# A change to a kernel

A Trainium2 kernel in raw Bass. Each change is traced through the code before it is run; then its result is given, and at the end why.

## The inputs

From the reference program:

~~~python
kernel_name = 'mk_xattn_ffn_d2_seqx_r8_659a2a'
~~~

The reference program's inputs, by name, type and shape:

~~~text
x: float32 [16, 56, 256]
ctx_2048: float32 [16, 1500, 256]
L0_xattn_Wq: float32 [256, 256]
L0_xattn_bq: float32 [256]
L0_xattn_Wkv: float32 [256, 512]
L0_xattn_bkv: float32 [512]
L0_xattn_Wp: float32 [256, 256]
L0_xattn_bp: float32 [256]
L0_ffn_gate_w: float32 [256, 32]
L0_ffn_wg: float32 [32, 256, 96]
L0_ffn_wu: float32 [32, 256, 96]
L0_ffn_wd: float32 [32, 96, 256]
L0_ffn_sg: float32 [256, 192]
L0_ffn_su: float32 [256, 192]
L0_ffn_sd: float32 [192, 256]
L1_xattn_decay: float32 []
L1_xattn_W_in: float32 [256, 256]
L1_xattn_b_in: float32 [256]
L1_xattn_W_out: float32 [256, 256]
L1_xattn_b_out: float32 [256]
L1_xattn_gamma: float32 [256]
L1_xattn_beta: float32 [256]
L1_ffn_router_w: float32 [8, 256]
L1_ffn_w1: float32 [8, 352, 256]
L1_ffn_w2: float32 [8, 256, 176]
~~~

## The kernel

This version passes the check below. Parts that the changes do not touch are left out, as marked.

~~~python
import math
from contextlib import ExitStack
import concourse.bass as bass
from concourse import mybir
BATCH, SEQ, DIM = 16, 56, 256
TOK = BATCH * SEQ
LCTX = 1500
NKEY = BATCH * LCTX
HEADS, HDIM = 16, 16
P = 128
NC = DIM // P
TT = 2 * SEQ
NTT = TOK // TT
HALF = TOK // 2
TPH = HALF // TT
KT = 125
GEN = 4
# ... lines 18 to 20 left out
CT = 24
CK = CT * KT
NCH = NKEY // CK
QB = P
NQB = TOK // QB
# ... lines 26 to 30 left out
SROWS = 6
# ... lines 32 to 41 left out
WGROUP = 6
BANK = 512
ROUND = 12582912.0
HALFWORD = 8388608.0 + 25600.0
# ... lines 46 to 50 left out
def build(nc, t):
# ... lines 52 to 56 left out
    def semaphore(name):
        return stages[-1].enter_context(nc.semaphore(name))
# ... lines 59 to 64 left out
    def two(name):
        return [semaphore(f"{name}{u}") for u in range(2)]
# ... lines 67 to 73 left out
    def dve_done(ins):
        ins.then_inc(dve_wrote, 1)
        dve.wait_ge(dve_wrote, 1).then_inc(dve_wrote, -1)
# ... lines 77 to 128 left out
    class LayerNorm:
# ... lines 130 to 135 left out
        def on_dve(self):
# ... lines 137 to 142 left out
            dve.tensor_scalar(self.std[:, :], self.mv[:, :, 1], EPS, None, ALU.add).then_inc(self.var_ready, 1)
# ... lines 144 to 168 left out
    def queries():
# ... lines 170 to 176 left out
        scale = sbuf(st, "q_scale_sb", [TT, NTT * HEADS])
# ... lines 178 to 183 left out
        h_ready, h_turned, hT_ready, q_ready = (
            semaphore(n) for n in ("hq_ready", "hq_turned", "hTq_ready", "q_ready"))
# ... lines 186 to 216 left out
        def dve_program():
# ... lines 218 to 238 left out
            def part(i):
# ... lines 240 to 270 left out
    def keys_and_values():
# ... lines 272 to 299 left out
        def part(i, u):
# ... lines 301 to 313 left out
        def sp_program():
            def load_ctx(n, u):
                sp.dma_start(cx[u][:, :, :], ctxT[:, :, bass.ds(n * GK, GK)]).then_inc(cx_ld[u], 16)
            def step(n, g, s, load, more, before):
# ... lines 318 to 321 left out
                if u == 1:
                    sp.wait_ge(v_ready, 1).then_inc(v_ready, -1)
                    sp.dma_start(v_raw[:, bass.ds(g, 1), :, :].rearrange("h o p n -> p h (o n)"),
                                 kv[s // 2][:, HEADS:, :, :].rearrange("p h t d -> p h (t d)")).then_inc(v_out[s // 2], 16)
# ... lines 326 to 334 left out
        def pe_program():
            def project(u):
                pe.wait_ge(cx_ld[u], 16).then_inc(cx_ld[u], -16)
                for i in range(GEN):
                    pe.wait_ge(kv_bank_free, 1).then_inc(kv_bank_free, -1)
                    for c in range(NC):
                        last = pe.matmul(psk[:, i, :], cx[u][:, c, i * KT:(i + 1) * KT], wkv[:, c, :],
                                         start=(c == 0), stop=(c == NC - 1))
                    last.then_inc(kv_ready, 1)
            def turn(u):
# ... lines 345 to 351 left out
            def step(n, g, s, load, more, before):
# ... lines 353 to 355 left out
                if before:
                    turn(1 - u)
# ... lines 358 to 360 left out
            turn(1)
            pe.wait_ge(kv_bank_free, GEN).then_inc(kv_bank_free, -GEN)
            pe.wait_ge(rows_free, 1).then_inc(rows_free, -1)
        def dve_program():
            def step(n, g, s, load, more, before):
                u, b, lo = s % 2, s // 2, s % 2 * GEN
                if u == 0:
                    dve.wait_ge(v_out[b], 16).then_inc(v_out[b], -16)
                for i in range(GEN):
                    dve.wait_ge(kv_ready, 1).then_inc(kv_ready, -1)
                    last = dve.tensor_tensor(kv[b][:, :, lo + i, :], psk[:, i, :].rearrange("p (g d) -> p g d", d=HDIM),
                                             bkv[:, :].rearrange("p (g d) -> p g d", d=HDIM), ALU.add)
# ... lines 373 to 379 left out
                kg = kv[b][:, 0:HEADS, lo:lo + GEN, :].rearrange("p h t d -> p t h d")
                vg = kv[b][:, HEADS:, lo:lo + GEN, :].rearrange("p h t d -> p h d t")
# ... lines 382 to 385 left out
                dve.tensor_scalar(of_step(k_scale, n), by_tile, 1.0 / QMAX, TINY, ALU.mult, ALU.max)
                dve_done(dve.tensor_tensor(v_amax[:, :], v_amax[:, :], v_top[:, :], ALU.max))
                inv = k_inv[:, bass.ds(n * GEN, GEN), :]
                dve_done(dve.reciprocal(inv, of_step(k_scale, n)))
                k4 = scaled[u][:, :].rearrange("p (t h d) -> p t h d", t=GEN, d=HDIM)
                dve_done(dve.tensor_tensor(k4, kg, per_head(inv), ALU.mult))
                dve.wait_ge(parts_free, 1).then_inc(parts_free, -1)
                dve.tensor_scalar(parts[u][:, :, 0:DIM], scaled[u][:, :].rearrange("p (t n) -> p t n", t=GEN),
                                  ROUND, ROUND, ALU.add, ALU.subtract).then_inc(kr_ready, 1)
# ... lines 395 to 399 left out
        def pool_program():
            def step(n, g, s, load, more, before):
# ... lines 402 to 404 left out
                pool.tensor_tensor(q4, ints(u), per_head(of_step(k_scale, n)), ALU.mult).then_inc(kq_ready, 1)
                pool.wait_ge(high_ready, 1).then_inc(high_ready, -1)
                pool.tensor_tensor(r4, q4, part(0, u), ALU.subtract).then_inc(rest_ready, 1)
                pool.wait_ge(mid_ready, 1).then_inc(mid_ready, -1)
                pool.tensor_tensor(part(2, u), r4, part(1, u), ALU.subtract).then_inc(low_ready, 1)
            over_steps(pool, step)
        def act_program():
            def store_rows(n, u):
# ... lines 413 to 420 left out
                act.dma_start(k_rows.rearrange("(b p) n -> p b n", p=P)[:, :, bass.ds(n * GK, GK)],
                              rows[u][:, :, :]).then_inc(rows_out[u], 16)
            def step(n, g, s, load, more, before):
                u = s % 2
                act.wait_ge(kq_ready, 1).then_inc(kq_ready, -1)
                act.activation(part(0, u), by_head(kq[u]), ACT.Copy).then_inc(high_ready, 1)
                act.wait_ge(rest_ready, 1).then_inc(rest_ready, -1)
                act.activation(part(1, u), by_head(rest[u]), ACT.Copy).then_inc(mid_ready, 1)
# ... lines 429 to 447 left out
    LAST = (HEADS - 1) % (P // HDIM) * HDIM
    SPREAD = {(NCH - 2, 4): (0, 0), (NCH - 2, 12): (0, 1), (NCH - 1, 4): (1, 0), (NCH - 1, 12): (1, 1)}
    SLOTS = 8
    LAG = 5
    QUART = HALF // 2
    UNITS = NQB * NPIECE
    SCORES = NCH * UNITS
    EARLY = (1, 0, 1, 0, 1, 1, 0, 1, 1, 1, 1, 1)
    STEPS = NCH * CT
# ... lines 457 to 462 stand in the diff
        st = ExitStack()
        k1 = [sbuf(st, f"k1_{u}", [ROWS1 + MROWS, CK + P - KT], bf16) for u in range(2)]
        k2 = [sbuf(st, f"k2_{u}", [MROWS, CK + P - KT], bf16) for u in range(2)]
# ... lines 466 to 468 left out
        vt = [sbuf(st, f"vt{u}", [KT, CT, HDIM], f16) for u in range(2)]
# ... lines 470 to 473 left out
        e = [sbuf(st, f"e{i}", [P, 2, HALF]) for i in range(SLOTS)]
        r = [sbuf(st, f"r{i}", [KT, 2, HALF]) for i in range(SLOTS)]
        zeros = sbuf(st, "zeros", [KT, HALF], bf16)
        sq = sbuf(st, "sq", [QB, NQB, HEADS])
        unit_max = sbuf(st, "unit_max", [QB, NQB, NCH * NPIECE])
# ... lines 479 to 481 left out
        z = sbuf(st, "attn_z_sb", [HEADS - 1, 4, HALF])
# ... lines 483 to 486 left out
        head_sel = sbuf(st, "head_sel", [HEADS, DIM])
# ... lines 488 to 492 left out
        TB = HEADS * NKEY // KT // P
        t_parts = sbuf(s1st, "t_parts", [KT, PARTS, HEADS, NKEY // KT], bf16)
        t_rows_sb = sbuf(s1st, "t_rows_sb", [P, PARTS, TB, KT], bf16)
        s1st.close()
        keep = sbuf(st, "keep", [P, LCTX])
        ones_c = raw[:, :, :].rearrange("p a n -> p (a n)")[:, 0:LCTX]
        weight = sbuf(st, "weight", [P, LCTX])
        wsum = sbuf(st, "wsum", [P, 1])
        cb = [sbuf(st, f"cb{u}", [P, NC, LCTX]) for u in range(2)]
        prod = weight
        csum = sbuf(st, "csum", [P, NC])
        ctx_sum = sbuf(st, "ctx_sum", [P, NC, BATCH])
        w_in = sbuf(st, "w_in", [P, NC, DIM])
        w_out = sbuf(st, "w_out", [P, NC, DIM])
        b_in = sbuf(st, "b_in", [P, NC])
        b_out = sbuf(st, "b_out", [BATCH, DIM])
        mean = sbuf(st, "mean_state", [P, NC, BATCH])
# ... lines 510 to 512 left out
        psav = psum(st, "ps_av", [P, BANK])
        last_banks = (ps2[0], ps1[3], ps2[1], ps2[2])
        ps_t = [x[:, :].bitcast(bf16).rearrange("p (i k) -> p i k", k=P) for x in ps2]
        vr_ld, vr_free, v_all_ready, v_inv_ready, less_ready = (
            semaphore(n) for n in ("vr_ld", "vr_free", "v_all_ready", "v_inv_ready", "less_ready"))
        vt_ready, vs_ready, zt_ready = semaphore("vt_ready"), semaphore("vs_ready"), semaphore("zt_ready")
        t_ready, t_turned, t_copied, t_stored = (
            semaphore(n) for n in ("t_ready", "t_turned", "t_copied", "t_stored"))
        k1_ld, k1_free, k2_ld, k2_free, sk_ld, v_free, q1_ld, q1_free, q2_ld, q2_free, cb_ld, cb_free = (
            two(n) for n in ("k1_ld", "k1_free", "k2_ld", "k2_free", "sk_ld", "v_free",
                             "q1_ld", "q1_free", "q2_ld", "q2_free", "cb_ld", "cb_free"))
        e_wrote = semaphore("e_wrote")
        s2_ready, s1_ready, s1_free = (semaphore(n) for n in ("s2_ready", "s1_ready", "s1_free"))
        pair_ready = semaphore("pair_ready")
        z_landed, raw_landed, raw_free, wp_landed, wp_last_landed, bp_landed = (
            semaphore(n) for n in ("z_landed", "raw_landed", "raw_free", "wp_landed", "wp_last_landed", "bp_landed"))
        z_ready, z_spread, scales_turned, wp_ready, wp_scaled, heads_ready = (
# ... lines 530 to 536 stand in the diff
            semaphore(n) for n in ("sums_done", "av_ready", "av_kept", "av_stored"))
        bias_landed, w_landed, sq_landed = semaphore("bias_landed"), semaphore("w_landed"), semaphore("sq_landed")
        b_in_ready, x_sum_ready, mean_ready, proj_ready, summary_ready = (
            semaphore(n) for n in ("b_in_ready", "x_sum_ready", "mean_ready", "proj_ready", "summary_ready"))
        class Turn:
            def __init__(self):
                self.used, self.banks = 0, 4
            def next(self):
                self.used += 1
                return ps1[self.used % self.banks]
        def pieces(step, second, more):
# ... lines 548 to 552 left out
            lo = sum(EARLY[:step - MAIN])
            return [(True, n) for n in range(lo, lo + EARLY[step - MAIN])] if more else []
        def value_steps(j, second, more):
            few = [i for i in range(SLOTS + 7, CT) if len(pieces(j * CT + i, second, more)) < 2]
            return (few[0], few[-1]) if len(few) > 1 else (SLOTS + 7, CT - 2)
        def score_bank(i, g, both):
            return last_banks[(2 * i + g) % 4] if both else ps2[(2 * i + g) % 3]
        def over_chunks(chunk):
            for j in range(NCH):
                chunk(j, j % 2, j == 0, j == NCH - 1)
        def over_heads(head):
            head(0, None, None, 0, True)
            head(1, 0, None, 1, True)
            for h in range(2, HEADS):
                head(h, h - 1, h - 2, h % 2, h < HEADS - 1)
            head(None, HEADS - 1, HEADS - 2, 0, False)
        def sp_program():
            def load_queries(h, y):
                sp.wait_ge(q1_free[y], 1).then_inc(q1_free[y], -1)
                for i in range(PARTS):
                    lo = ROWS1 + i * HDIM
                    sp.dma_start(q1[y][lo:lo + HDIM, :], q_rows[bass.ds(h * QROWS, HDIM), :]).then_inc(q1_ld[y], 16)
            def load_scaled_queries(h, y):
                sp.wait_ge(q2_free[y], 1).then_inc(q2_free[y], -1)
                sp.dma_start(q2[y][SROWS:MROWS, :], q_rows[bass.ds(h * QROWS + HDIM, HROWS), :])\
                  .then_inc(q2_ld[y], 16)
            def load_first(h, j, u):
                sp.wait_ge(k1_free[u], 1).then_inc(k1_free[u], -1)
                sp.dma_start(k1[u][ROWS1:ROWS1 + HROWS, 0:CK],
                             k_rows[bass.ds(h * HROWS + DIM, HROWS), bass.ds(j * CK, CK)]).then_inc(k1_ld[u], 16)
            def load_second(h, j, u):
                sp.wait_ge(k2_free[u], 1).then_inc(k2_free[u], -1)
                for i in range(PARTS):
                    lo = SROWS + i * HDIM
                    sp.dma_start(k2[u][lo:lo + HDIM, 0:CK],
                                 k_rows[bass.ds(h * HDIM, HDIM), bass.ds(j * CK, CK)]).then_inc(k2_ld[u], 16)
                sp.dma_start(k2[u][0:SROWS, 0:CK],
                             t_rows[:, bass.ds(h * (NKEY // KT) + j * CT, CT), :].rearrange("r t k -> r (t k)"))\
                  .then_inc(k2_ld[u], 16)
                sp.dma_start(sk[u][:, :], k_scale[:, bass.ds(h, 1), bass.ds(j * CT, CT)]
                             .rearrange("p o t -> p (o t)")).then_inc(sk_ld[u], 16)
            def load_pair(h, j, u):
                sp.wait_ge(k1_free[u], 1).then_inc(k1_free[u], -1)
                for i in range(PARTS):
                    lo = ROWS1 + SROWS + i * HDIM
                    sp.dma_start(k1[u][lo:lo + HDIM, 0:CK],
                                 k_rows[bass.ds(h * HDIM, HDIM), bass.ds(j * CK, CK)]).then_inc(k1_ld[u], 16)
                sp.dma_start(k1[u][ROWS1:ROWS1 + SROWS, 0:CK],
                             t_rows[:, bass.ds(h * (NKEY // KT) + j * CT, CT), :].rearrange("r t k -> r (t k)"))\
                  .then_inc(k1_ld[u], 16)
            def load_paired_queries(h, y):
                sp.wait_ge(q1_free[y], 1).then_inc(q1_free[y], -1)
                sp.dma_start(q1[y][ROWS1 + SROWS:ROWS1 + MROWS, :], q_rows[bass.ds(h * QROWS + HDIM, HROWS), :])\
                  .then_inc(q1_ld[y], 16)
            def load_values(h, j):
                groups = CT // VGEN
                sp.wait_ge(vr_free, 1).then_inc(vr_free, -1)
                sp.dma_start(vr[:, :, :].rearrange("p (g t) d -> p g (t d)", t=VGEN),
                             v_raw[bass.ds(h, 1), bass.ds(j * groups, groups), :, :].rearrange("h g p n -> p (h g) n"))\
                  .then_inc(vr_ld, 16)
            def load_context(b, u):
                sp.wait_ge(cb_free[u], 1).then_inc(cb_free[u], -1)
                sp.dma_start(cb[u][:, :, :], ctxT[:, :, bass.ds(b * LCTX, LCTX)]).then_inc(cb_ld[u], 16)
            def load_summary_weights():
                with nc.allow_non_contiguous_dma(reason="a bias as columns, once"):
                    sp.dma_start(b_in[:, :], t["L1_xattn_b_in"].rearrange("(c p) -> p c", p=P)).then_inc(bias_landed, 16)
                sp.dma_start(b_out[:, :], bcast(t["L1_xattn_b_out"], BATCH)).then_inc(bias_landed, 16)
# ... lines 620 to 626 left out
            def load_kept_sums():
                sp.wait_ge(av_stored, 128)
                sp.dma_start(z[:, :, :], attn_z[:, 0:HEADS - 1, :].rearrange("g h n -> h g n")).then_inc(z_landed, 16)
# ... lines 630 to 632 left out
            def store_sums(h):
                sp.wait_ge(av_kept, 1).then_inc(av_kept, -1)
                for c in range(4):
                    sp.dma_start(attn_sums[c // 2, c % 2, bass.ds(h * HDIM, HDIM), :],
                                 av[c * QUAD:c * QUAD + HDIM, :]).then_inc(av_stored, 16)
                    sp.dma_start(attn_z[c, bass.ds(h, 1), :], av[c * QUAD + HDIM:c * QUAD + WIDE, :])\
                      .then_inc(av_stored, 16)
            def head(h1, h2, finished, y, more):
                def chunk(j, u, head_start, last):
                    if h1 is not None:
                        load_first(h1, j, u)
                        if head_start:
                            load_queries(h1, y)
                    if h2 is not None:
                        load_values(h2, j)
                        load_second(h2, j, u)
                    if h1 is None:
                        if head_start:
                            load_paired_queries(h2, y)
                        load_pair(h2, j, u)
                    if h1 is not None and j == 1:
                        load_scaled_queries(h1, y)
                    if finished is not None and j == 2:
                        store_sums(finished)
                    if h1 is None and j == 4:
                        load_kept_sums()
                    if h1 is None:
                        load_context(j * 2, 0)
                        load_context(j * 2 + 1, 1)
                        if head_start:
                            load_summary_weights()
                if h2 is not None and finished is None:
                    sp.wait_ge(t_stored, 16 * SROWS).then_inc(t_stored, -16 * SROWS)
                over_chunks(chunk)
# ... lines 667 to 672 left out
            for g in range(2):
                sp.dma_start(wp_last[g * QUAD:g * QUAD + HDIM, :], wp[LAST:P, NC - 1, :]).then_inc(wp_last_landed, 16)
            for u in range(2):
                sp.wait_ge(q1_free[u], 1).then_inc(q1_free[u], -1)
                sp.wait_ge(q2_free[u], 1).then_inc(q2_free[u], -1)
                sp.wait_ge(k1_free[u], 1).then_inc(k1_free[u], -1)
                sp.wait_ge(k2_free[u], 1).then_inc(k2_free[u], -1)
# ... lines 680 to 689 stand in the diff
                        pe.sem_inc(q2_free[y], 1)
            def score(i, g, u, y):
                pe.matmul(score_bank(i, g, False)[:, 0:HALF], k2[u][:, i * KT:i * KT + P],
# ... lines 693 to 699 stand in the diff
                        pe.sem_inc(q1_free[y], 1)
            def score_pair(i, u, y):
                rows = slice(ROWS1, ROWS1 + MROWS)
                pe.matmul(score_bank(i, 0, True)[:, 0:HALF], k2[u][:, i * KT:i * KT + P], q2[1 - y][:, 0:HALF],
# ... lines 704 to 706 left out
            def piece(n, y):
                j, at, b = n // UNITS, n % UNITS // NQB, n % NQB
                u = j % 2
                ps = turn.next()
                rows = slice(ROWS1, ROWS1 + HROWS)
                if n == 0:
                    pe.wait_ge(q1_ld[y], 48).then_inc(q1_ld[y], -48)
                if n % UNITS == 0:
                    pe.wait_ge(k1_ld[u], 16).then_inc(k1_ld[u], -16)
# ... lines 716 to 735 stand in the diff
                        last = pe.matmul(psav[c:c + WIDE, lo:hi], zt[u][0:ONES_ROW + 1, i + s, :],
                                         e[(i + s) % SLOTS][0:ONES_ROW + 1, g, lo:hi],
                                         start=False, stop=False, skip_group_check=True, tile_position=(0, c))
                if head_end:
                    pe_done(last)
                    pe.sem_inc(e_free, 2)
                    pe.sem_inc(sums_done, 1)
                elif part == 1:
                    last.then_inc(e_free, 2)
# ... lines 745 to 747 left out
            def clear_sums():
                for g in range(4):
                    pe.matmul(psav[g * QUAD:(g + 1) * QUAD, 0:HALF], zeros[:, 0:QUAD], zeros[:, :],
                              start=True, stop=True, tile_position=(0, g * QUAD))
            def shift_rows(places):
                pe.wait_ge(shift_ready, 1).then_inc(shift_ready, -1)
                for lo in (0, 4):
                    ps = turn.next()
                    pe.wait_ge(s1_free, 1).then_inc(s1_free, -1)
                    for at in places:
                        for b in range(lo, min(lo + 4, NQB)):
                            last = pe.matmul(ps[at:at + SROWS, (b - lo) * QB:(b - lo + 1) * QB], shift_parts[:, b, :],
                                             ident_b[:, :], start=True, stop=True, tile_position=(0, at))
                    last.then_inc(shift_turned, 1)
            def turn_t_rows(n):
# ... lines 763 to 766 left out
                for i in range(8):
                    part, b = divmod(n * 8 + i, TB)
                    flat = t_parts[:, part, :, :].rearrange("p h t -> p (h t)")
                    last = pe.transpose(ps_t[n % 3][:, i, 0:KT], flat[:, b::TB], ident_b[0:KT, 0:KT])
                last.then_inc(t_turned, 1)
            def sum_values(u, half):
                pe.wait_ge(vt_ready, 1).then_inc(vt_ready, -1)
                flat = vt[u][:, :, :].rearrange("p t d -> p (t d)")
                ps = turn.next()
# ... lines 776 to 778 left out
            def turn_scales():
                ps = turn.next()
                pe.wait_ge(s1_free, 1).then_inc(s1_free, -1)
                for c in range(NC):
                    last = pe.matmul(ps[:, c:c + 1], v_scale[0:1, c * P:(c + 1) * P], one[:, :], start=True, stop=True)
                last.then_inc(scales_turned, 1)
            def spread_z(c, g):
                rows = P if c == 0 else LAST
                ps = turn.next()
                if (c, g) == (0, 0):
                    pe.wait_ge(z_ready, 1).then_inc(z_ready, -1)
                pe.wait_ge(s1_free, 1).then_inc(s1_free, -1)
                pe.matmul(ps[0:rows, 0:HALF], head_sel[0:HEADS - 1, c * P:c * P + rows], z[:, g, :],
                          start=True, stop=True).then_inc(z_spread, 1)
            def project(tiles):
                for i in tiles:
# ... lines 795 to 797 left out
                    for c in range(NC):
# ... lines 799 to 801 left out
            def project_last():
                pe.wait_ge(fold_ready, 1).then_inc(fold_ready, -1)
                pe.wait_ge(av_ready, 1).then_inc(av_ready, -1)
                for weights, ps, ready in ((fold_z, ps2[0], z_folded), (fold, ps2[1], av_folded)):
                    for g in range(2):
                        last = pe.matmul(ps[g * QUAD:g * QUAD + HDIM, 0:HALF], weights[:, g, :], av[:, :],
# ... lines 808 to 819 left out
            def head(h1, h2, finished, y, more):
                first, second = h1 is not None, h2 is not None
                def step_sums(i, u, head_start):
                    at = i - LAG - (1 - i % 2)
                    if not second:
                        return
                    if head_start and i == LAG:
                        if finished is not None:
# ... lines 828 to 836 stand in the diff
                        pe.wait_ge(q2_ld[1 - y], 16).then_inc(q2_ld[1 - y], -16)
                        pe.wait_ge(q2_ready, 1).then_inc(q2_ready, -1)
                    if second:
                        pe.wait_ge(k2_ld[u], 64).then_inc(k2_ld[u], -64)
                    if not first:
                        pe.wait_ge(k1_ld[u], 64).then_inc(k1_ld[u], -64)
                    for i in range(CT) if not first else ():
                        if i < 2 and head_start:
                            for w, g in (((CT - 2, 1),), ((CT - 1, 0), (CT - 1, 1)))[i]:
                                exponentials(w, g, 1 - u, y, True)
# ... lines 847 to 850 left out
                        if (j, i) == (NCH - 2, 0):
# ... lines 852 to 854 left out
                        step_sums(i, u, head_start)
                        if i in summed:
                            sum_values(1 - u, summed.index(i))
                    for i in range(CT) if first else ():
# ... lines 859 to 861 left out
                        for g in range(2):
                            if second:
                                w = i - 1 - (g == 0)
                                if w >= 0:
                                    exponentials(w, 1 - g, u, 1 - y, last)
                                elif not head_start:
                                    exponentials(w + CT, 1 - g, 1 - u, 1 - y, False)
                                elif finished is not None:
                                    exponentials(w + CT, 1 - g, 1 - u, y, True)
                                score(i, g, u, 1 - y)
                            if g == 0:
                                step_sums(i, u, head_start)
                                if i in summed:
                                    sum_values(1 - u, summed.index(i))
# ... lines 876 to 883 left out
                if not first:
                    pe.wait_ge(s1_free, 4).then_inc(s1_free, -1)
                    turn.banks = 3
                    pe.wait_ge(q1_ld[y], 16).then_inc(q1_ld[y], -16)
                over_chunks(chunk)
# ... lines 889 to 892 left out
            def last_exponentials(i):
                for g in range(2):
                    paired_exponentials(i, g, 1, 0, True)
            pe.wait_ge(w_landed, 32).then_inc(w_landed, -32)
            pe.wait_ge(b_in_ready, 1).then_inc(b_in_ready, -1)
            pe.wait_ge(s1_free, 3).then_inc(s1_free, -3)
            for m in range(NC):
                for c in range(NC):
                    last = pe.matmul(ps1[0][:, m * BATCH:(m + 1) * BATCH], w_in[:, c, m * P:(m + 1) * P], ctx_sum[:, c, :],
# ... lines 902 to 908 stand in the diff
                                 start=(c == 0), stop=(c == NC - 1))
            last.then_inc(proj_ready, 1)
# ... lines 911 to 922 stand in the diff
                if i == 0:
                    act.wait_ge(sk_ld[u], 16).then_inc(sk_ld[u], -16)
                if i % 2 == 0:
                    act.wait_ge(e_free, 2).then_inc(e_free, -2)
                    if v_used and i == SLOTS - 2:
                        act.sem_inc(v_free[1 - u], 1)
                for g in range(2):
                    ready = pair_ready if both and g == 1 else s2_ready
                    act.wait_ge(ready, 1).then_inc(ready, -1)
                    act.activation(e[i % SLOTS][0:KT, g, :], score_bank(i, g, both)[0:KT, 0:HALF], ACT.Exp,
                                   scale=sk[u][:, i:i + 1]).then_inc(e_wrote, 1)
            def copy_t_rows(n):
                act.wait_ge(t_turned, 1).then_inc(t_turned, -1)
                part, b = divmod(n * 8, TB)
                act.activation(t_rows_sb[:, part, b:b + 8, :], ps_t[n % 3][:, :, 0:KT], ACT.Copy).then_inc(t_wrote, 1)
                act.wait_ge(t_wrote, 1).then_inc(t_wrote, -1)
                act.sem_inc(t_copied, 1)
                if b == TB - 8:
                    for r in ((0, 1, 2), (3, 4), (5,))[part]:
                        act.dma_start(t_rows[r].rearrange("(q b) k -> q b k", b=TB), t_rows_sb[:, part, :, :])\
                           .then_inc(t_stored, 16)
            def copy_sums():
                act.wait_ge(sums_done, 1).then_inc(sums_done, -1)
                act.wait_ge(av_stored, 128).then_inc(av_stored, -128)
                act.activation(av[:, :], psav[:, 0:HALF], ACT.Copy).then_inc(av_ready, 1)
            def head(h1, h2, finished, y, more):
                def chunk(j, u, head_start, last):
                    if h2 is None:
                        return
                    for i in range(CT):
                        scores(i, u, not head_start or finished is not None, h1 is None)
                        if head_start and finished is not None and i == LAG - 2:
                            copy_sums()
# ... lines 956 to 958 left out
                over_chunks(chunk)
# ... lines 960 to 964 left out
            act.wait_ge(e_free, SLOTS).then_inc(e_free, -SLOTS)
            act.wait_ge(v_free[0], 1).then_inc(v_free[0], -1)
        def dve_program():
            turn = Turn()
            def piece(n, y):
                j, at, b = n // UNITS, n % UNITS // NQB, n % NQB
                ps = turn.next()
                dve.wait_ge(s1_ready, 1).then_inc(s1_ready, -1)
                top = dve.tensor_reduce(unit_max[:, b, j * NPIECE + at:j * NPIECE + at + 1], ps[:, 0:SB], axis=AX.X,
# ... lines 974 to 982 left out
            def head_max(h1):
                dve_done(dve.tensor_reduce(run_max[:, :], unit_max[:, :, :], axis=AX.X, op=ALU.max))
                dve_done(dve.tensor_tensor(shift[:, :], run_max[:, :],
                                           sq[:, :, bass.ds(h1, 1)].rearrange("p b o -> p (b o)"), ALU.mult))
                dve_done(dve.tensor_scalar(shift[:, :], shift[:, :], -1.0, LOG255, ALU.mult, ALU.add))
# ... lines 988 to 995 left out
            def shift_rows(y, pair):
                for lo, hi in ((0, BANK), (BANK, TOK)):
                    ps = turn.next()
                    dve.wait_ge(shift_turned, 1).then_inc(shift_turned, -1)
                    if pair:
                        rows = slice(ROWS1, ROWS1 + SROWS)
                        dve_done(dve.tensor_copy(q1[1 - y][rows, lo:hi], ps[rows, 0:hi - lo]))
                    copied = dve.tensor_copy(q2[y][0:SROWS, lo:hi], ps[0:SROWS, 0:hi - lo])
                    copied.then_inc(s1_free, 1) if lo == 0 else dve_done(copied)
                dve.sem_inc(s1_free, 1)
                dve.sem_inc(q2_ready, 1)
            def value_sums(u, half):
                ps = turn.next()
# ... lines 1009 to 1017 left out
            def value_scales():
                dve.wait_ge(v_all_ready, 1).then_inc(v_all_ready, -1)
                dve_done(dve.tensor_scalar(v_scale[:, :], v_all[:, :], 1.0 / QMAX, TINY, ALU.mult, ALU.max))
                dve.reciprocal(v_inv[:, :], v_scale[:, :]).then_inc(v_inv_ready, 1)
            def weights():
                dve_done(dve.memset(ones_c[:, :], 1.0))
                dve.wait_ge(decay_ready, 1).then_inc(decay_ready, -1)
                dve_done(dve.tensor_scalar(keep[:, :], ones_c[:, :], decay[:, 0:1], None, ALU.mult))
# ... lines 1026 to 1046 stand in the diff
                dve.wait_ge(scales_turned, 1).then_inc(scales_turned, -1)
                for c in range(NC):
                    last = dve.tensor_tensor(wp[:, c, :], wp[:, c, :], ps[:, c:c + 1].to_broadcast([P, DIM]), ALU.mult)
                dve_done(last)
                dve.sem_inc(s1_free, 1)
                dve.sem_inc(wp_ready, 1)
                dve.sem_inc(wp_scaled, 1)
            def add_steps(c):
                rows = P if c == 0 else LAST
                dve.wait_ge(raw_landed, 64).then_inc(raw_landed, -64)
                dve_done(dve.tensor_tensor(raw[0:rows, 0:2, :], raw[0:rows, 0:2, :], raw[0:rows, 2:4, :], ALU.add))
            def normalise(c, g):
                rows = P if c == 0 else LAST
                ps = turn.next()
                dve.wait_ge(z_spread, 1).then_inc(z_spread, -1)
                dve_done(dve.tensor_tensor(hT[0:rows, c, g * HALF:(g + 1) * HALF], raw[0:rows, g, :], ps[0:rows, 0:HALF],
                                           ALU.mult))
                dve.sem_inc(s1_free, 1)
                if (c, g) == (0, 1):
                    dve.sem_inc(raw_free, 1)
            def add_bias():
                dve.wait_ge(bp_landed, 16).then_inc(bp_landed, -16)
# ... lines 1069 to 1076 stand in the diff
                    add_steps(j - (NCH - 2))
                if (j, i) in SPREAD:
# ... lines 1079 to 1084 stand in the diff
                dve_done(dve.reciprocal(attn_last[:, :], ps2[0][0:QUAD + HDIM, 0:HALF]))
                dve.wait_ge(av_folded, 1).then_inc(av_folded, -1)
                dve.tensor_tensor(attn_last[:, :], attn_last[:, :], ps2[1][0:QUAD + HDIM, 0:HALF], ALU.mult)\
                   .then_inc(last_ready, 1)
            def head(h1, h2, finished, y, more):
# ... lines 1090 to 1104 stand in the diff
                            head_max(h1)
                        if first and step == MAIN + 1:
                            high_part()
                        if first and step == MAIN + 3:
                            other_parts()
                        for ahead, n in todo[:-1]:
                            piece(n, 1 - y if ahead else y)
                        if i in summed:
                            value_sums(1 - u, summed.index(i))
                        for ahead, n in todo[-1:]:
                            piece(n, 1 - y if ahead else y)
                        if first and step == MAIN + TURNED:
                            shift_rows(y, not more)
                        if not second and last and i == 0:
                            value_scales()
                over_chunks(chunk)
            for u in range(2):
                dve.sem_inc(k1_free[u], 1)
                dve.sem_inc(k2_free[u], 1)
                dve.sem_inc(q1_free[u], 1)
                dve.sem_inc(q2_free[u], 1)
# ... lines 1126 to 1132 stand in the diff
                dve.tensor_tensor(fold[:, g, :], ident[:, lo:lo + HDIM], ident[:, lo + 2 * QUAD:lo + 2 * QUAD + HDIM], ALU.add)
                lo += HDIM
                last = dve.tensor_tensor(fold_z[:, g, :], ident[:, lo:lo + 1].to_broadcast([P, HDIM]),
                                         ident[:, lo + 2 * QUAD:lo + 2 * QUAD + 1].to_broadcast([P, HDIM]), ALU.add)
            last.then_inc(fold_ready, 1)
            dve.wait_ge(sq_landed, 16).then_inc(sq_landed, -16)
            over_heads(head)
            dve.wait_ge(bias_landed, 32).then_inc(bias_landed, -32)
            dve.tensor_scalar(b_in[:, :], b_in[:, :], wsum[:, 0:1], None, ALU.mult).then_inc(b_in_ready, 1)
            dve.wait_ge(x_sum_ready, 1).then_inc(x_sum_ready, -1)
            for m in range(NC):
                last = dve.tensor_scalar(mean[:, m, :], ps1[0][:, m * BATCH:(m + 1) * BATCH], b_in[:, m:m + 1], 1.0 / LCTX,
                                         ALU.add, ALU.mult)
            last.then_inc(mean_ready, 1)
            dve.wait_ge(proj_ready, 1).then_inc(proj_ready, -1)
            dve.tensor_tensor(summary[:, :], ps1[1][0:BATCH, 0:DIM], b_out[:, :], ALU.add).then_inc(summary_ready, 1)
            last_head()
# ... lines 1150 to 1157 stand in the diff
                if half == 0:
                    pool.wait_ge(vr_ld, 16).then_inc(vr_ld, -16)
                part = vr[:, half * VTILES:(half + 1) * VTILES, :]
                pool_done(pool.tensor_tensor(part, part,
                                             v_inv[:, bass.ds(h * HDIM, HDIM)].rearrange("p (o d) -> p o d", o=1)
                                             .to_broadcast([KT, VTILES, HDIM]), ALU.mult))
            def whole_values(u, half):
                if half == 0:
                    pool.wait_ge(v_free[u], 1).then_inc(v_free[u], -1)
                tiles = slice(half * VTILES, (half + 1) * VTILES)
                pool_done(pool.tensor_scalar(vt[u][:, tiles, :], vr[:, tiles, :], ROUND, ROUND, ALU.add, ALU.subtract))
# ... lines 1169 to 1177 stand in the diff
                        whole_values(1 - u, WHOLE.index(i))
            def scale_parts():
                high, mid, low = (t_parts[:, i, :, :].rearrange("p h t -> p t h") for i in range(PARTS))
                pool_done(pool.tensor_copy(high, k_inv[:, :, :]))
# ... lines 1182 to 1202 left out
            for i in range(SLOTS):
                pool_done(pool.memset(e[i][3 * QUAD:, :, :], OFFSET))
            pool.sem_inc(ones_ready, 1)
            pool.partition_all_reduce(v_all[:, :], v_amax[:, :], KT, bass.bass_isa.ReduceOp.absmax)\
                .then_inc(v_all_ready, 1)
            for u in range(2):
                pool.sem_inc(v_free[u], 1)
            pool.sem_inc(vr_free, 1)
            pool.wait_ge(v_inv_ready, 1).then_inc(v_inv_ready, -1)
            for half in range(2):
# ... lines 1213 to 1221 stand in the diff
        dve_program()
        pool_program()
        st.close()
    stage(attention)
    key_st.close()
    class Experts:
        def __init__(self, st, tag, n_exp, f, ffn):
            self.n, self.f, self.ffn = n_exp, f, ffn
            self.tiles = [(lo, min(P, n_exp * f - lo)) for lo in range(0, n_exp * f, P)]
# ... lines 1231 to 1235 left out
            (self.sel_ready, self.parts_ready, self.comb_turned, self.comb_ready, self.gate_full, self.w_full,
             self.up_full, self.gate_ready, self.w_read, self.hid_ready, self.dn_done) = (
                semaphore(n + tag) for n in ("sel_ready", "cparts_ready", "comb_turned", "comb_ready", "gate_full",
# ... lines 1239 to 1242 left out
        def on_sp(self, w_gu, w_dn, used=None):
            for i, ld in enumerate(self.w_ld):
                lo, hi = i * WGROUP, min((i + 1) * WGROUP, len(self.tiles))
                if used is not None:
                    sp.wait_ge(used, 1).then_inc(used, -1)
                sp.dma_start(self.ffn.gu_w[:, lo:hi, :], w_gu[:, lo:hi, :]).then_inc(ld, 16)
                sp.dma_start(self.ffn.dn_w[:, lo:hi, :], w_dn[:, lo:hi, :]).then_inc(ld, 16)
# ... lines 1250 to 1262 left out
        def on_pe(self, hT, used=None):
            ffn = self.ffn
            def inner(ps, x, n, g, lo):
                for c in range(NC):
                    at = c * 2 * P + lo
                    last = pe.matmul(ps[0:n, 0:HALF], ffn.gu_w[:, x, at:at + n], hT[:, c, g * HALF:(g + 1) * HALF],
                                     start=(c == 0), stop=(c == NC - 1))
                return last
            def spread(x, n, g):
                lo = self.tiles[x][0]
                pe.matmul(ffn.ps_w[0:n, 0:HALF], self.sel[:, lo:lo + n], self.combT[:, g * HALF:(g + 1) * HALF],
# ... lines 1274 to 1326 left out
        def on_dve(self):
            ffn = self.ffn
            for h, x, n, g in self.halves():
                dve.wait_ge(self.gate_ready, 1).then_inc(self.gate_ready, -1)
                dve.wait_ge(self.w_full, 1).then_inc(self.w_full, -1)
                dve_done(dve.tensor_tensor(ffn.weighted[h % 2][0:n, :], ffn.ps_w[0:n, 0:HALF], ffn.gate[0:n, :], ALU.mult))
# ... lines 1333 to 1336 left out
                dve.tensor_tensor(ffn.hid[h % 2][0:n, :], ffn.ps_up[0:n, 0:HALF], ffn.weighted[h % 2][0:n, :], ALU.mult)\
                   .then_inc(self.hid_ready, 1)
            dve.wait_ge(self.dn_done, 2).then_inc(self.dn_done, -2)
            dve_done(dve.tensor_tensor(resid[:, :, :], resid[:, :, :], ffn.ps_down, ALU.add))
    class HiddenLayers:
        def __init__(self, st, psa, psb):
            self.gu_w = sbuf(st, "gu_w", [P, FT0, NC * 2 * P])
# ... lines 1344 to 1369 left out
    def first_block(st, h, hT, ps, psb, experts, used):
        comb = experts.comb
        gw = sbuf(st, "gate_w", [P, NC, N_EXP0])
# ... lines 1373 to 1421 left out
    def second_block(st, h, hT, ps, psb, experts, used):
# ... lines 1423 to 1436 left out
        rw_landed, gb_landed, sel_ready, summed = (
            semaphore(n) for n in ("rw_landed", "gb_landed", "sel_ready", "summed"))
# ... lines 1439 to 1501 left out
    def epilogue():
# ... lines 1503 to 1508 left out
        first, second = Experts(st, "0", N_ALL0, F0, ffn), Experts(st, "1", N_EXP1, F1, ffn)
# ... lines 1510 to 1557 left out
~~~

## The check

Each version is built for the chip and then run in the instruction-level simulator with its race detector on. The run must end, and the outputs must be finite and agree with the reference within bounds. A version can fail by a data race, a semaphore race, a deadlock, NaN or inf, wrong values, a read of memory that it has not written, or a refusal by the build. The simulator fills memory that was never written with NaN and refuses most reads of bytes that still belong to an earlier tile.

## Change 1, to the kernel above

~~~diff
--- before.py
+++ after.py
@@ -457,6 +457,7 @@
     MAIN = STEPS - len(EARLY)
     TURNED = len(EARLY) // 2
     SCALED, WHOLE = (5, 8), (SLOTS + 2, SLOTS + 5)
+    WEIGHED = (0, 4, 8, 12)
     VTILES = CT // 2
     VCOLS = CT * HDIM // 2
     def attention():
@@ -530,7 +531,8 @@
             semaphore(n) for n in ("z_ready", "z_spread", "scales_turned", "wp_ready", "wp_scaled", "heads_ready"))
         fold_ready, z_folded, av_folded, last_ready = (
             semaphore(n) for n in ("fold_ready", "z_folded", "av_folded", "last_ready"))
-        e_ready, e_free, r_ready, r_free = (semaphore(n) for n in ("e_ready", "e_free", "r_ready", "r_free"))
+        e_ready, e_free, r_ready, e_odd, r_odd = (
+            semaphore(n) for n in ("e_ready", "e_free", "r_ready", "e_odd", "r_odd"))
         ones_ready, decay_landed, decay_ready = (semaphore(n) for n in ("ones_ready", "decay_landed", "decay_ready"))
         shift_ready, shift_turned, q2_ready = (semaphore(n) for n in ("shift_ready", "shift_turned", "q2_ready"))
         sums_done, av_ready, av_kept, av_stored = (
@@ -680,10 +682,10 @@
                 sp.wait_ge(cb_free[u], 1).then_inc(cb_free[u], -1)
         def pe_program():
             turn = Turn()
-            def exponentials(i, g, u, y, last):
+            def exponentials(i, g, u, y, last, shared=False):
                 pe.wait_ge(e_wrote, 1).then_inc(e_wrote, -1)
                 if g == 1:
-                    pe.sem_inc(e_ready, 1)
+                    pe.sem_inc(e_odd if shared and i % 2 else e_ready, 1)
                 if g == 1 and i == CT - 1:
                     pe.sem_inc(k2_free[u], 1)
                     if last:
@@ -693,7 +695,7 @@
                           q2[y][:, g * HALF:(g + 1) * HALF], start=True, stop=True,
                           tile_position=(0, 0)).then_inc(s2_ready, 1)
             def paired_exponentials(i, g, u, y, last):
-                exponentials(i, g, u, 1 - y, last)
+                exponentials(i, g, u, 1 - y, last, shared=True)
                 if g == 1 and i == CT - 1:
                     pe.sem_inc(k1_free[u], 1)
                     if last:
@@ -716,20 +718,22 @@
                 pe.wait_ge(s1_free, 1).then_inc(s1_free, -1)
                 pe.matmul(ps[:, 0:SB], q1[y][rows, b * QB:(b + 1) * QB], k1[u][rows, at * SB:(at + 1) * SB],
                           start=True, stop=True, tile_position=(ROWS1, 0)).then_inc(s1_ready, 1)
-            def sums(i, u, part, head_end=False):
+            def sums(i, u, part, head_end=False, shared=False):
                 lo, hi = part * QUART, (part + 1) * QUART
                 if part == 0:
-                    pe.wait_ge(r_ready, 2).then_inc(r_ready, -2)
+                    if shared:
+                        pe.wait_ge(r_ready, 1).then_inc(r_ready, -1)
+                        pe.wait_ge(r_odd, 1).then_inc(r_odd, -1)
+                    else:
+                        pe.wait_ge(r_ready, 2).then_inc(r_ready, -2)
                     if i == 0:
                         pe.wait_ge(zt_ready, 1).then_inc(zt_ready, -1)
                 for s in range(2):
                     words = r[(i + s) % SLOTS][:, :, :].bitcast(f16)
                     for g in range(2):
                         c = (2 * s + g) * QUAD
-                        last = pe.matmul(psav[c:c + HDIM, lo:hi], vt[u][:, i + s, :], words[:, g, 2 * lo:2 * hi:2],
+                        pe.matmul(psav[c:c + HDIM, lo:hi], vt[u][:, i + s, :], words[:, g, 2 * lo:2 * hi:2],
                                          start=False, stop=False, skip_group_check=True, tile_position=(0, c))
-                if part == 1:
-                    last.then_inc(r_free, 2)
                 for s in range(2):
                     for g in range(2):
                         c = (2 * s + g) * QUAD
@@ -828,9 +832,10 @@
                             sums_read()
                         clear_sums()
                     if at >= 0:
-                        sums(at, u, 1 - i % 2)
+                        sums(at, u, 1 - i % 2, shared=not first)
                     elif not head_start or finished is not None:
-                        sums(at + CT, 1 - u, 1 - i % 2, head_end=head_start and i == LAG - 1)
+                        sums(at + CT, 1 - u, 1 - i % 2, head_end=head_start and i == LAG - 1,
+                             shared=not first and not head_start)
                 def chunk(j, u, head_start, last):
                     summed = value_steps(j, second, more) if (last if not second else first or not last) else ()
                     if second and head_start:
@@ -902,7 +907,7 @@
                                      start=(c == 0), stop=(c == NC - 1))
             last.then_inc(x_sum_ready, 1)
             last_exponentials(CT - 2)
-            sums(CT - 6, 1, 1)
+            sums(CT - 6, 1, 1, shared=True)
             pe.wait_ge(mean_ready, 1).then_inc(mean_ready, -1)
             for c in range(NC):
                 last = pe.matmul(ps1[1][0:BATCH, 0:DIM], mean[:, c, :], w_out[:, c, :],
@@ -911,12 +916,12 @@
             last_exponentials(CT - 1)
             pe.wait_ge(heads_ready, 1).then_inc(heads_ready, -1)
             pe.wait_ge(wp_ready, 1).then_inc(wp_ready, -1)
-            sums(CT - 4, 1, 0)
+            sums(CT - 4, 1, 0, shared=True)
             project((4, 5))
-            sums(CT - 4, 1, 1)
+            sums(CT - 4, 1, 1, shared=True)
             project((6, 7))
-            sums(CT - 2, 1, 0)
-            sums(CT - 2, 1, 1, head_end=True)
+            sums(CT - 2, 1, 0, shared=True)
+            sums(CT - 2, 1, 1, head_end=True, shared=True)
             project_last()
         def act_program():
             def scores(i, u, v_used, both):
@@ -1026,21 +1031,28 @@
                 dve_done(dve.tensor_tensor_scan(weight[:, :], keep[:, :], ones_c[:, :], 0.0, ALU.mult, ALU.add))
                 dve_done(dve.tensor_reduce(wsum[:, :], weight[:, :], axis=AX.X, op=ALU.add))
                 dve_done(dve.tensor_copy(keep[:, :], weight[:, ::-1]))
-            def weigh_context(b, u):
-                dve.wait_ge(cb_ld[u], 16).then_inc(cb_ld[u], -16)
-                for c in range(NC):
-                    dve_done(dve.tensor_tensor_reduce(out=prod[:, :], in0=cb[u][:, c, :], in1=keep[:, :], scale=1.0,
-                                                      scalar=0.0, op0=ALU.mult, op1=ALU.add,
-                                                      accum_out=csum[:, c:c + 1]))
-                dve.sem_inc(cb_free[u], 1)
-                dve_done(dve.tensor_copy(ctx_sum[:, :, bass.ds(b, 1)], csum[:, :].rearrange("p (c o) -> p c o", o=1)))
-            def invert_z():
+            def rounded(i):
+                dve.wait_ge(e_odd, 1).then_inc(e_odd, -1)
+                dve.tensor_scalar(r[i % SLOTS][:, :, :], e[i % SLOTS][0:KT, :, :], 1.0, HALFWORD, ALU.mult, ALU.add)\
+                   .then_inc(r_odd, 1)
+            def weigh_context(b, c):
+                u = b % 2
+                if c == 0:
+                    dve.wait_ge(cb_ld[u], 16).then_inc(cb_ld[u], -16)
+                dve_done(dve.tensor_tensor_reduce(out=prod[:, :], in0=cb[u][:, c, :], in1=keep[:, :], scale=1.0,
+                                                  scalar=0.0, op0=ALU.mult, op1=ALU.add,
+                                                  accum_out=csum[:, c:c + 1]))
+                if c == NC - 1:
+                    dve.sem_inc(cb_free[u], 1)
+                    dve_done(dve.tensor_copy(ctx_sum[:, :, b], csum[:, :]))
+            def add_z():
                 dve.wait_ge(z_landed, 16).then_inc(z_landed, -16)
                 dve_done(dve.tensor_tensor(z[:, 0:2, :], z[:, 0:2, :], z[:, 2:4, :], ALU.add))
-                for i in range(4):
-                    part = z[:, i // 2, i % 2 * QUART:(i % 2 + 1) * QUART]
-                    last = dve.reciprocal(part, part)
-                last.then_inc(z_ready, 1)
+            def invert_part(i):
+                part = z[:, i // 2, i % 2 * QUART:(i % 2 + 1) * QUART]
+                dve_done(dve.reciprocal(part, part))
+                if i == 3:
+                    dve.sem_inc(z_ready, 1)
             def scale_projection():
                 ps = turn.next()
                 dve.wait_ge(wp_landed, 16).then_inc(wp_landed, -16)
@@ -1069,8 +1081,10 @@
                 dve_done(dve.tensor_tensor(resid[:, :, :], resid[:, :, :], bp[:, :].rearrange("p (o d) -> p o d", o=1)
                                            .to_broadcast([TT, NTT, DIM]), ALU.add))
             def kept_sums(j, i):
-                if (j, i) == (NCH - 3, 8):
-                    invert_z()
+                if j == NCH - 3 and i == 2:
+                    add_z()
+                if j == NCH - 3 and i in (6, 10, 14, 18):
+                    invert_part((i - 6) // 4)
                 if (j, i) == (NCH - 2, 0):
                     scale_projection()
                 if j >= NCH - 2 and i == 2:
@@ -1079,6 +1093,7 @@
                     normalise(*SPREAD[j, i])
                 if (j, i) == (NCH - 1, CT - 1):
                     dve.sem_inc(heads_ready, 1)
+                if (j, i) == (NCH - 1, CT - 6):
                     add_bias()
             def last_head():
                 dve.wait_ge(z_folded, 1).then_inc(z_folded, -1)
@@ -1090,15 +1105,16 @@
                 first, second = h1 is not None, h2 is not None
                 def chunk(j, u, head_start, last):
                     summed = value_steps(j, second, more) if (last if not second else first or not last) else ()
-                    if not first:
-                        if head_start:
-                            turn.banks = 3
-                            weights()
-                        weigh_context(j * 2, 0)
-                        weigh_context(j * 2 + 1, 1)
+                    if not first and head_start:
+                        turn.banks = 3
+                        weights()
                     for i in range(CT):
                         step = j * CT + i
                         todo = pieces(step, second, more) if first else []
+                        if not first and i % 2 == 1:
+                            rounded(i)
+                        if not first and i in WEIGHED:
+                            weigh_context(j * 2 + WEIGHED.index(i) // NC, WEIGHED.index(i) % NC)
                         if not first:
                             kept_sums(j, i)
                         if first and step == MAIN:
@@ -1126,7 +1142,6 @@
                 dve.sem_inc(cb_free[u], 1)
             dve.sem_inc(s1_free, 4)
             dve.sem_inc(e_free, SLOTS)
-            dve.sem_inc(r_free, SLOTS)
             dve.sem_inc(av_stored, 128)
             for g in range(2):
                 lo = g * QUAD
@@ -1150,8 +1165,6 @@
         def pool_program():
             def rounded(i):
                 pool.wait_ge(e_ready, 1).then_inc(e_ready, -1)
-                if i % 2 == 0:
-                    pool.wait_ge(r_free, 2).then_inc(r_free, -2)
                 pool.tensor_scalar(r[i % SLOTS][:, :, :], e[i % SLOTS][0:KT, :, :], 1.0, HALFWORD, ALU.mult, ALU.add)\
                     .then_inc(r_ready, 1)
             def scaled_values(h, half):
@@ -1169,9 +1182,10 @@
                 pool.sem_inc(vt_ready, 1)
                 if half == 1:
                     pool.sem_inc(vr_free, 1)
-            def chunk(u, h):
+            def chunk(u, h, shared):
                 for i in range(CT):
-                    rounded(i)
+                    if not shared or i % 2 == 0:
+                        rounded(i)
                     if h is not None and i in SCALED:
                         scaled_values(h, SCALED.index(i))
                     if h is not None and i in WHOLE:
@@ -1213,9 +1227,8 @@
                 scaled_values(0, half)
                 whole_values(0, half)
             for n in range(1, HEADS * NCH + 1):
-                chunk((n - 1) % 2, n // NCH if n < HEADS * NCH else None)
+                chunk((n - 1) % 2, n // NCH if n < HEADS * NCH else None, n > (HEADS - 1) * NCH)
             pool.wait_ge(vr_free, 1).then_inc(vr_free, -1)
-            pool.wait_ge(r_free, SLOTS).then_inc(r_free, -SLOTS)
         sp_program()
         pe_program()
         act_program()
~~~

### Trace

1. The hunks in order.
- `WEIGHED = (0, 4, 8, 12)` is added.
- Semaphore `r_free` goes; `e_odd` and `r_odd` come.
- PE `exponentials` gains `shared`: odd `i` then raises `e_odd` instead of `e_ready`.
- `paired_exponentials` passes `shared=True`.
- PE `sums` gains `shared`: it waits 1 on `r_ready` and 1 on `r_odd` instead of 2 on `r_ready`. Its `r_free` increment is dropped.
- `step_sums` and the tail after the last head pass `shared`.
- DVE gains `rounded(i)` (reads `e`, writes `r`). `weigh_context` is split by `c`, and `invert_z` is split into `add_z` and `invert_part`.
- `kept_sums` moves those pieces, and moves `add_bias` to (7, 18).
- The DVE chunk loop calls `rounded` at odd `i` and `weigh_context` at 0, 4, 8, 12.
- The `r_free` initial increment, Pool's waits and the final Pool drain go.
- Pool `chunk` gets `shared`, true for `n > (HEADS - 1) * NCH`.

2. Constants: CK = 24*125 = 3000, NKEY = 24000, so NCH = 8. Pool runs n = 1..128; n = 121..128 are shared, the eight chunks of head 15. On PE the shared path is `not first`, the call `head(None, 15, 14, 0, False)`, the same eight chunks.

3. Without `r_free`, can Pool or DVE overwrite an `r` slot still being read? For i = 8, slot 0: ACT does `act.wait_ge(e_free, 2)` before rewriting `e[0]`. PE raises `e_free` by `last.then_inc(e_free, 2)` on the last part-1 matmul, issued after the matmuls reading `r`. The Trainium skill's TensorE page states that MATMULs start and complete in program order, so those reads are over. Then ACT gives `e_wrote`, PE gives `e_ready` or `e_odd`, and only then is `r[0]` written. At a head end, `pe_done(last)` precedes `pe.sem_inc(e_free, 2)`. The removed semaphore was implied by this chain.

4. Does the switch between heads keep its counts? In chunk 0 of head 15, PE first runs `exponentials(w, g, 1 - u, y, True)` for steps 22 and 23 of head 14, with `shared` false, so both raise `e_ready`. Pool's n = 120 takes both. `sums(at + CT, ...)` there gets `shared=not first and not head_start`, false, and waits 2 on `r_ready`. In chunk 1 it is true, for pairs (even, odd) of chunk 0. `at` is i-5 for odd i and i-6 for even i, always even, so `i + 1` is the odd step DVE rounds. Each shared chunk gives 12 `e_ready`, 12 `e_odd`, 12 `r_ready` and 12 `r_odd`, consumed in equal numbers. Balanced.

5. Are the new DVE operands legal and written? `e[i % SLOTS][0:KT, :, :]` and `r[...]` are SBUF fp32 tiles with start partition 0, the operands Pool used. `e` was written by ACT before `e_wrote`. `ctx_sum[:, :, b]` against `csum[:, :]` is [P, NC] on both sides, b from 0 to 15. Channel order per b is c = 0, then 1, with `cb_ld[u]` taken once at c = 0 and `cb_free[u]` given at c = 1. Each DVE result ends in `dve_done`. Nothing is found here.

6. `add_z` at (5, 2) and `invert_part` at 6, 10, 14, 18 precede `scale_projection` at (6, 0); `z_ready` rises once, at i == 3. `spread_z` on PE waits for it. SP issues `load_kept_sums` at j = 4. The exact PE place of `spread_z` is in left-out lines; SPREAD starts at (6, 4), which is later.

7. DVE now waits on PE at every odd step; can this stop a middle trip? At i = 9, PE `sums(4)` needs `r_odd` of step 5. DVE `rounded(5)` needs `e_odd` of 5, given by the paired exponentials before that sum (two steps behind, judging by what the tail leaves over: CT-2 and CT-1). Work before `rounded(5)` is `weigh_context` at 0 and 4, which waits on loads only. At i = 23, `rounded(23)` comes before any `value_sums` of that step, and PE gives exponentials 23 early in the next chunk, before `sums(0)` at its i = 5 needs `zt_ready`. Middle chunks run on.

8. The last chunk has no next chunk, so who gives `e_odd` for step 23? The tail of `pe_program` runs, in this order:
- `pe.wait_ge(b_in_ready, 1)`
- the `ctx_sum` matmuls, `x_sum_ready`
- `last_exponentials(CT - 2)`
- `sums(CT - 6, 1, 1, shared=True)`
- `pe.wait_ge(mean_ready, 1)`
- the projection, `proj_ready`
- `last_exponentials(CT - 1)`.

The last one calls `paired_exponentials(23, g, 1, 0, True)`, whose g = 1 performs `pe.sem_inc(e_odd if shared and i % 2 else e_ready, 1)`. This is the 96th and last `e_odd`; before it only 95 exist.

9. The DVE side: in chunk j = 7 of the last head, `for i in range(CT)` reaches i = 23 and calls `rounded(23)`, which does `dve.wait_ge(e_odd, 1)`. It has consumed 95 increments and asks for the 96th. After it, in program order, come `heads_ready`, the end of `over_heads(head)`, and `dve.tensor_scalar(b_in...).then_inc(b_in_ready, 1)`, then `mean_ready`.

10. Could `b_in_ready` come from elsewhere, or could the 96th increment come earlier? The only printed increment of `b_in_ready` is the DVE line after `over_heads(head)`, and `mean_ready` likewise follows it. The DVE queue cannot pass a blocked wait. On PE, step 23 of the last chunk is processed only in the tail: each exponential call consumes one `e_wrote`, and ACT gives two per step, so an earlier call for step 23 would leave the tail call short. PE therefore waits at `b_in_ready` for DVE, while DVE waits at `e_odd` for PE. Before the change DVE took nothing from `exponentials` in that chunk, so it reached `b_in_ready` freely.

11. Does another engine break the ring? Pool takes only even steps and gives `r_ready`. ACT gives `e_wrote`, which PE never gets to consume. SP supplies neither semaphore. The cycle is independent of timing.

12. Ranking: the slot reuse after dropping `r_free` is ordered, and the counts balance. The ring of `rounded(23)`, `b_in_ready` and `last_exponentials(CT - 1)` is met on every schedule, at the end of the last head. The forecast is a deadlock.

Verdict before the run: it deadlocks (chance of passing: 4 in 100).

### Result

The version deadlocked.

~~~text
DeadlockException: Deadlock detected!
simulate(): machine quiescent with 5 timeline(s) still parked — deadlock:
  Core 0: PE waits for DVE, DVE waits for PE.
  The program has branches, so an instruction said to be still to come may never run.
  Core 0: PE is stuck at I-57260 (EventSemaphore, just before kernel.py:906): b_in_ready (Sem218) is 0 and must be >= 1. DVE I-84364 (TensorScalarPtr, kernel.py:1156) would add 1, but comes 4 instructions after I-84360, where DVE is stuck.
  Core 0: DVE is stuck at I-84360 (EventSemaphore, just before kernel.py:1036): e_odd (Sem203) is 0 and must be >= 1. PE I-57282 (EventSemaphore, just after kernel.py:913) would add 1, but comes 22 instructions after I-57260, where PE is stuck.
  Core 0: PL is stuck at I-92051 (EventSemaphore, just before kernel.py:1168): e_ready (Sem200) is 0 and must be >= 1. PE I-57268 (EventSemaphore, just before kernel.py:735) would add 1, but comes 8 instructions after I-57260, where PE is stuck.
  Core 0: SP is stuck at I-3220 (EventSemaphore, just after kernel.py:676): q1_free0 (Sem169) is 0 and must be >= 1. PE I-57286 (EventSemaphore) would add 1, but comes 26 instructions after I-57260, where PE is stuck.
  Core 0: ACT is stuck at I-71538 (EventSemaphore, just before kernel.py:952): sums_done (Sem211) is 0 and must be >= 1. PE I-57339 (EventSemaphore, just before kernel.py:811) would add 1, but comes 79 instructions after I-57260, where PE is stuck.
~~~

## Trying a fix

Steps 8 to 10 found it: PE parked at b_in_ready (906), DVE at e_odd (1036), PE's increment 22 instructions ahead. The repair can raise e_odd for step 23 before PE waits for b_in_ready; moving both last_exponentials calls does so and keeps DVE's share.

~~~diff
--- before.py
+++ after.py
@@ -900,4 +900,6 @@
                     paired_exponentials(i, g, 1, 0, True)
             pe.wait_ge(w_landed, 32).then_inc(w_landed, -32)
+            last_exponentials(CT - 2)
+            last_exponentials(CT - 1)
             pe.wait_ge(b_in_ready, 1).then_inc(b_in_ready, -1)
             pe.wait_ge(s1_free, 3).then_inc(s1_free, -3)
@@ -907,5 +909,4 @@
                                      start=(c == 0), stop=(c == NC - 1))
             last.then_inc(x_sum_ready, 1)
-            last_exponentials(CT - 2)
             sums(CT - 6, 1, 1, shared=True)
             pe.wait_ge(mean_ready, 1).then_inc(mean_ready, -1)
@@ -914,5 +915,4 @@
                                  start=(c == 0), stop=(c == NC - 1))
             last.then_inc(proj_ready, 1)
-            last_exponentials(CT - 1)
             pe.wait_ge(heads_ready, 1).then_inc(heads_ready, -1)
             pe.wait_ge(wp_ready, 1).then_inc(wp_ready, -1)
~~~

ACT can write steps 22 and 23 before the tail's sums: their slots 6 and 7 were released by sums(14) part 1 at i = 20. PE then gives e_odd, DVE passes rounded(23) and raises b_in_ready. Every count stays equal. Freeing k1, k2, q1 and q2 earlier is safe because their scores have finished. The remaining risk is a race or a wait in left-out lines, hidden so far by the stop; it seems small. Chance of passing: 88 in 100.

The patched version passed the check.

The run confirms the reordering: PE's tail, DVE's last rounding and the semaphore counts agree, with no race reported; the patched version was not run on a chip. The patch cures the fault and keeps all of the change. The `ctx_sum` matmuls and `sums(CT - 6, 1, 1, shared=True)` now follow the last `e_wrote` waits. Moving only DVE's `b_in` multiply would leave `mean_ready` as a second ring.

## Why change 1 failed

The rule comes from the code: each engine's stream stops at an unmet wait, so two engines hang when each one's increment stands behind its own wait for the other. The Trainium skill's hang page lists unsatisfiable semaphore waits as a cause of hangs, so a chip would hang too (not run). In the passing kernel Pool did all the rounding, so DVE reached `b_in_ready` without needing PE's last exponentials.

The trace in hindsight. The forecast was right, by the true cause; steps 8 to 10 decided it. The counts 96 and 95 hold.

Step 5 is false in "Each DVE result ends in `dve_done`": the result of `rounded` ends in `.then_inc(r_odd, 1)`, which PE waits for. Its "fp32 tiles" rests on a left-out default of `sbuf`.

Step 7's two-step distance was inferred from the tail, since the loop line is left out; the pass of the patched version agrees with middle chunks running on. Step 7 is also false in "Work before `rounded(5)` is `weigh_context` at 0 and 4, which waits on loads only": `rounded(1)` and `rounded(3)` come first, and `kept_sums` adds work there in some chunks; in chunk 6, a middle one, `scale_projection` at (6, 0) and `normalise` at (6, 4) wait for `scales_turned` and `z_spread`, which PE gives. Step 6 left the place of `spread_z` open. Removing `r_free` drew no report in the patched version's run either.

To carry over. When work in a loop moves to another engine and makes it wait per step, follow the loop's last trip into the other engine's tail, and check that no wait there, before an increment that the moved-to engine waits for, needs something that engine does only after that wait, be it later in the last trip or after the loop.
